# A change to a kernel

A Trainium2 kernel in raw Bass. Each change is traced through the code before it is run; then its result is given, and at the end why.

## The inputs

From the reference program:

~~~python
kernel_name = 'mk_xattn_ffn_d1_seqx_r8_465f9f'
~~~

The reference program's inputs, by name, type and shape:

~~~text
x: float32 [32, 64, 512]
ctx_4096: float32 [32, 64, 512]
L0_xattn_Wq: float32 [512, 4096]
L0_xattn_bq: float32 [4096]
L0_xattn_Wkv: float32 [512, 2048]
L0_xattn_bkv: float32 [2048]
L0_xattn_Wo: float32 [4096, 512]
L0_xattn_bo: float32 [512]
L0_ffn_router_w: float32 [8, 512]
L0_ffn_router_b: float32 [8]
L0_ffn_A: float32 [8, 16, 512]
L0_ffn_Bm: float32 [8, 512, 16]
~~~

## The kernel

This version passes the check below. Parts that the changes do not touch are left out, as marked.

~~~python
from contextlib import ExitStack
from itertools import count
import concourse.bass as bass
import concourse.mybir as mybir
F32 = mybir.dt.float32
F32R = mybir.dt.float32r
ACT = mybir.ActivationFunctionType
ALU = mybir.AluOpType
AX = mybir.AxisListType.X
P = 128
B, L, D = 32, 64, 512
NH, NKV, HD = 32, 8, 128
G = NH // NKV
KC = D // P
TOK = B * L
TILES = TOK // P
UTOK = 512
UNITS = TOK // UTOK
NU = NKV * UNITS
DUOS = UNITS // 2
ND = NU // 2
UB = UTOK // L
PAIRS = UB // 2
QR = 32
UT = UTOK // P
# ... lines 26 to 31 left out
E, R = 8, 16
ER = E * R
FN = ER + E
ETILES = 8
EBATCHES = TILES // ETILES
ATT_SCALE = 1.0 / float(HD) ** 0.5
# ... lines 38 to 41 left out
LN_STEPS = 10
RING = 4
# ... lines 44 to 49 stand in the diff
USE_OF = {op: n for n, op in enumerate(OP_OF[k] for k in (1, 6, 2, 7, 4, 5, 3))}
BUF_OF = {0: 0, 1: 1, 2: 2, 3: 3, 5: 0, 4: 2, 6: 1}
# ... lines 52 to 58 stand in the diff
FIRST_HIGHS = [("c11", 0), ("c11", 1), ("c21", 0), ("c21", 1), ("c22", 0), ("c12", 0), ("c22", 1), ("c12", 1)]
FIRST_HIGH_AT = {name: n + 1 for n, name in enumerate(FIRST_HIGHS)}
FIRST_LOWS = [("c11", 0), ("c11", 1), ("c21", 0), ("c21", 1), ("c22", 0), ("c12", 0), ("c22", 1), ("c12", 1)]
FIRST_LOW_AT = {name: n + 1 for n, name in enumerate(FIRST_LOWS)}
PLACE = {"c11": (0, 0), "c12": (1, 0), "c21": (0, 2), "c22": (1, 2)}
# ... lines 64 to 82 left out
def start_order():
    late = [8, 12, 9, 13, 10, 14, 11, 15]
    early = [0, 4, 1, 5, 2, 6, 3, 7]
# ... lines 86 to 109 left out
    after = {("V", 0, 7): [("S", 8)], ("K", 0, 0, 0): [("S", 12)], ("K", 0, 0, 2): [("n", 8), ("n", 12)],
             ("V", 1, 3): [("n", 10), ("n", 14)],
             ("V", 2, 5): [("S", 0)], ("K", 2, 0, 0): [("S", 4)], ("K", 2, 1, 3): [("n", 0), ("n", 4)]}
    before = {}
# ... lines 114 to 121 left out
def build(nc, x, ctx_in, wq, bq, wkv, bkv, wo, bo, router_w, router_b, A, Bm, out, keys_dram, values_dram):
    ctx = ExitStack()
    with ctx:
# ... lines 125 to 151 left out
        oT_h, oT_l = (xo[:, 4 + i].rearrange("p s k n -> p (s k) n") for i in range(2))
# ... lines 153 to 160 left out
        kT = sb("kT", [P, UB, 2, L], F32R)
        v_raw = sb("v_raw", [P, PAIRS, HD])
        v_h, v_l = sb("v_h", [P, PAIRS, HD], F32R), sb("v_l", [P, PAIRS, HD], F32R)
        parts = sb("parts", [P, 7, D])
# ... lines 165 to 181 left out
        banks = ctx.enter_context(nc.psum_tensor("banks", [P, RING + 4, 512], F32))
        def choice(batch):
            tiles, rows = ({}, {})
# ... lines 185 to 193 left out
        ring, att, turn = banks[:, 0:RING, :], banks[:, RING:RING + 2, :], banks[:, RING + 2:RING + 4, :]
# ... lines 195 to 198 left out
        w_loaded, wo_loaded, k_loaded, v_loaded = sem("w_loaded"), sem("wo_loaded"), sem("k_loaded"), sem("v_loaded")
# ... lines 200 to 209 left out
        small_high, x_high, q_high, k_high = sem("small_high"), sem("x_high"), sem("q_high"), sem("k_high")
        diff_high, copied = sem("diff_high"), sem("copied")
        half_copied, exp_done = sem("half_copied"), sem("exp_done")
        max_swapped, sum_swapped = sem("max_swapped"), sem("sum_swapped")
        v_high, p_high, o_high = sem("v_high"), sem("p_high"), sem("o_high")
# ... lines 215 to 217 left out
        summed, y_added, combined, diff_step = sem("summed"), sem("y_added"), sem("combined"), sem("diff_step")
        s_added, s_turned, max_done, peak_done = sem("s_added"), sem("s_turned"), sem("max_done"), sem("peak_done")
        sum_done, total_done, inv_done, p_turned = sem("sum_done"), sem("total_done"), sem("inv_done"), sem("p_turned")
        o_low = sem("o_low")
# ... lines 222 to 226 left out
        p_low, q_low, diff_ready, diff_low = sem("p_low"), sem("q_low"), sem("diff_ready"), sem("diff_low")
# ... lines 228 to 260 left out
        kv_value, kv_free, stored = [], [], {}
        for m, name in enumerate(kv_order):
# ... lines 263 to 271 stand in the diff
        def chunk_of(part, c):
            return part[:, 2 * c:2 * c + 2, :].rearrange("p n q -> p (n q)")
        def out_rows_of(part, c, i):
            return part.rearrange("p h (c n i l) -> p c i n h l", c=2, i=2, l=L)[:, c, i]
# ... lines 276 to 299 left out
        def slot_of(name, r):
            if name == "c21":
                return parts[:, 4 if r == 0 else 5, :]
            return parts[:, {"x": (5, 6), "c11": (5, 6), "y": (2, 0), "w": (2, 0), "c12": (2, 0), "z": (1, 3),
# ... lines 304 to 322 stand in the diff
            return (w_block(0, 0), w_block(0, 1), s2, s3, s1, w_block(1, 1), s4)[op]
        EXPERT_BANKS = ((2, 3, 6), (7, 4, 2))
# ... lines 325 to 327 left out
        def expert_banks(batch):
            return [(bank, slice(3 * n, min(3 * n + 3, ETILES))) for n, bank in enumerate(EXPERT_BANKS[batch])]
        block = ctx.enter_context(nc.Block())
        @block.sync
        def _(sp):
# ... lines 333 to 360 left out
            def values_at(g, T, i):
                rows = values_dram[bass.ds(g * L, L), T * UB * HD:(T + 1) * UB * HD]
# ... lines 363 to 445 left out
            def duo(g, p):
                d = g * DUOS + p
                last_group = isinstance(g, int) and g == NKV - 1
                last = last_group and p == DUOS - 1
                def product(k):
                    return d * len(PROD) + PROD_AT[k, 1] + 1
# ... lines 452 to 490 left out
        def _(pool):
# ... lines 492 to 496 left out
            for e in range(E):
                last = nc.gpsimd.memset(rev[:, e:e + 1], float(E - e))
            last.then_inc(const_ready, 1)
            pool.wait_ge(const_ready, 2)
            def low(dst, src, high_part):
                return nc.gpsimd.tensor_tensor(dst, src, high_part.bitcast(F32), ALU.subtract)
# ... lines 503 to 510 left out
            def split_q(g, ops, first):
                for op in ops:
                    pool.wait_ge(w_high, QLOWS + g * OPS + USE_OF[op] + 1)
                    low(w_l[:, op], w_source(op, first), w_h[:, op]).then_inc(w_low, 1)
            def query_low(d, c, r):
                pool.wait_ge(q_high, d * 8 + high_at(d, c, r))
                low(q_place(qT_l, c, r), slot_of(c, r).rearrange("p (b l) -> p b l", l=L),
                    q_place(qT_h, c, r)).then_inc(q_low, 1)
            def shift(u, c):
                blocks = slice(c * D // QR, (c + 1) * D // QR)
                pool.wait_ge(peak_done, u * 2 + c + 1)
                nc.gpsimd.tensor_tensor(s[:, blocks, :], s[:, blocks, :],
                                        row_max[:, blocks].unsqueeze(2).broadcast_to([P, D // QR, QR]),
                                        ALU.subtract).then_inc(shifted, 1)
            def normalise(u, c):
                blocks = slice(c * D // QR, (c + 1) * D // QR)
                pool.wait_ge(inv_done, u * 2 + c + 1)
                nc.gpsimd.tensor_tensor(s[:, blocks, :], s[:, blocks, :],
                                        row_sum[:, blocks].unsqueeze(2).broadcast_to([P, D // QR, QR]),
                                        ALU.mult).then_inc(probs_ready, 1)
            def probs_low(u, c):
                pool.wait_ge(p_high, u * 2 + c + 1)
                low(chunk_of(pT_l, c), sT[:, c * D:(c + 1) * D], chunk_of(pT_h, c)).then_inc(p_low, 1)
            def keys_low(u):
                pool.wait_ge(k_high, u + 1)
                low(kT[:, :, 1, :], k_raw[:], kT[:, :, 0, :]).then_inc(k_low, 1)
# ... lines 537 to 610 left out
            def duo(g, p):
                d = g * DUOS + p
                last_group = isinstance(g, int) and g == NKV - 1
                split = p == 1 and not last_group
# ... lines 615 to 624 left out
                query_low(d, "c11", 1)
                query_low(d, "c21", 0)
                values_low(2 * d - 1)
                query_low(d, "c21", 1)
                normalise(2 * d - 1, 1)
# ... lines 630 to 657 stand in the diff
            split_wv(1)
            differences(0)
# ... lines 660 to 705 left out
        def _(act):
# ... lines 707 to 721 left out
            def split_q(g, ops, first):
                for op in ops:
                    if op in COMBOS:
                        act.wait_ge(combined, g * 4 + COMBOS[op])
                    else:
                        act.wait_ge(w_loaded, (STEPS + g) * 16)
                    high(w_h[:, op], w_source(op, first)).then_inc(w_high, 1)
# ... lines 729 to 752 left out
                act.dma_start(x_dram[duo, op], xo[:, op].rearrange("p s k n -> p (s k n)").bitcast(F32)).then_inc(block_stored[op], 16)
            def first_product(d, p, r):
# ... lines 755 to 761 stand in the diff
            def keys_high(u):
                act.wait_ge(k_loaded, u * 16 + 16)
                high(kT[:, :, 0, :], k_raw[:]).then_inc(k_high, 1)
            def probs_high(u, c):
                act.wait_ge(p_turned, u * 2 + c + 1)
                high(chunk_of(pT_h, c), sT[:, c * D:(c + 1) * D]).then_inc(p_high, 1)
# ... lines 768 to 779 stand in the diff
                    last = act.copy(dst[(q + 1) * QR:(q + 2) * QR, blocks], src[q * QR:(q + 1) * QR, blocks])
                return last
            def copy_half(u, c):
                act.wait_ge(scores_filled, u * 4 + 2 * c + 2)
                act.copy(half[L:P, c], att_s[L:P, :, 0, :])
                act.copy(half[0:L, c], att_s[0:L, :, 1, :]).then_inc(half_copied, 1)
            def swap_max(u, c):
                act.wait_ge(max_done, u * 2 + c + 1)
                swap(other, row_max, slice(c * D // QR, (c + 1) * D // QR)).then_inc(max_swapped, 1)
            def exponents(u, c):
                blocks = slice(c * D // QR, (c + 1) * D // QR)
                act.wait_ge(shifted, u * 2 + c + 1)
                nc.scalar.activation(s[:, blocks, :], s[:, blocks, :], ACT.Exp, scale=ATT_SCALE).then_inc(exp_done, 1)
            def swap_sum(u, c):
                act.wait_ge(sum_done, u * 2 + c + 1)
                swap(other, row_sum, slice(c * D // QR, (c + 1) * D // QR)).then_inc(sum_swapped, 1)
# ... lines 796 to 879 left out
            def duo(g, p):
                d = g * DUOS + p
                last_group = isinstance(g, int) and g == NKV - 1
                split, last = p == 1 and not last_group, p == 1 and last_group
                def wo_high_part(c):
                    if p == 1:
                        if c == 0:
                            act.wait_ge(out_filled, 2 * d * UT - 2 * UT)
# ... lines 888 to 890 left out
                keys_high(2 * d)
                first_product(d, p, 1)
                exponents(2 * d - 1, 0)
# ... lines 894 to 945 stand in the diff
                    tile_high(name)
# ... lines 947 to 1015 left out
        def _(dve):
            def low(dst, src, high_part):
                return nc.vector.tensor_tensor(dst, src, high_part.bitcast(F32), ALU.subtract)
            def tile_low(name):
# ... lines 1020 to 1032 left out
                else:
# ... lines 1034 to 1038 left out
                    low(xo[:, 6, 1, :, cols], src[:, 2:4, :], xo[:, 6, 0, :, cols]).then_inc(tile_emptied, 1)
            def keys_or_values(name):
# ... lines 1041 to 1050 left out
                else:
                    head = NH + chunk * KVH + name[3]
                    ins = nc.vector.tensor_scalar(parts[:, kv_slot[m], :], ring[:, start_slot(n), :], bias[:, head:head + 1],
                                                  None, ALU.add)
                ins.then_inc(ring_emptied, 1)
            def combine_w(g, what, first):
                s2, s1, s3, s4 = w_combos(first)
                if what == 1:
                    dve.wait_ge(w_loaded, (STEPS + g) * 16)
                    if first:
# ... lines 1061 to 1075 stand in the diff
                for t in range(t0, t0 + 4):
                    tile_stats(kind, t)
                ln_combine(kind, t0)
            def tile_stats(kind, t):
                if kind == "f":
                    dve.wait_ge(y_added, (NU - UNITS) * UT + t + 1)
                else:
                    dve.wait_ge(x_loaded[t], 16)
                nc.vector.bn_stats(stats[:, t, :], y[:, t, :]).then_inc(ln_step, 1)
            def ln_combine(kind, t0):
# ... lines 1086 to 1089 left out
                nc.vector.tensor_tensor(mean[:, four], mean_e, mean_o, ALU.add).then_inc(ln_step, 1)
                nc.vector.tensor_tensor(apart[:], mean_e, mean_o, ALU.subtract).then_inc(ln_step, 1)
                nc.vector.tensor_tensor(rstd[:, four], sq_e, sq_o, ALU.add).then_inc(ln_step, 1)
# ... lines 1093 to 1095 left out
                nc.vector.tensor_scalar(rstd[:, four], rstd[:, four], 1.0 / D, LN_EPS, ALU.mult,
                                        ALU.add).then_inc(ln_step, 1)
                dve.wait_ge(ln_step, done + 10)
                nc.vector.scalar_tensor_tensor(out=rstd[:, four], in0=apart[:], scalar=0.25, in1=rstd[:, four],
                                               op0=ALU.mult, op1=ALU.add).then_inc(var_ready, 1)
            def ln_tile(kind, t):
# ... lines 1102 to 1106 left out
                if kind == "f" and t < 2:
                    dve.wait_ge((k_low, wo_low)[t], (NU, (STEPS + NKV) * KC)[t])
                nc.vector.tensor_scalar(xn_tail[n % 2] if kind == "f" else xn[:, n % 2, :], y[:, t, :],
                                        mean[:, t:t + 1], rstd[:, t:t + 1],
# ... lines 1111 to 1117 stand in the diff
                if not isinstance(d, int) or d > 0:
                    dve.wait_ge(q_low, d * 8 - 8 + low_at(d - 1, name, r))
            def y_sum(d, p, r):
                dve.wait_ge(copied, d * 2 + r + 1)
                slot_free(d, "c12", r)
                nc.vector.tensor_tensor(slot_of("y", r), product_of(d, p, 6, r), slot_of("x", r), ALU.add).then_inc(summed, 1)
            def z_sum(g, d, p, r):
# ... lines 1125 to 1128 left out
                nc.vector.tensor_tensor(slot_of("z", r), product_of(d, p, 7, r), slot_of("y", r), ALU.add).then_inc(summed, 1)
            def w_sum(d, p, r):
                made(d, "z", r)
                nc.vector.tensor_tensor(slot_of("w", r), product_of(d, p, 5, r), slot_of("y", r), ALU.add).then_inc(summed, 1)
            def query_sum(d, p, c, r):
                k, what = {"c11": (2, "x"), "c21": (4, "z"), "c22": (5, "z"), "c12": (3, "w")}[c]
                if c == "c21" and r == 0:
                    slot_free(d, "c21", 0)
                elif c == "c21":
                    dve.wait_ge(q_low, d * 8 + low_at(d, "c11", 0))
                made(d, {"c11": "y", "c21": "z", "c22": "c21", "c12": "w"}[c], r)
                nc.vector.scalar_tensor_tensor(out=slot_of(c, r), in0=product_of(d, p, k, r), scalar=q_bias(c, r),
                                               in1=slot_of(what, r), op0=ALU.add, op1=ALU.add).then_inc(summed, 1)
            def s_add(u, c):
                cols = slice(c * D, (c + 1) * D)
                dve.wait_ge(half_copied, u * 2 + c + 1)
                if not isinstance(u, int) or u > 0:
                    dve.wait_ge(p_low, u * 2 - 1 + c)
                whole = sT[:, cols].rearrange("p (n q) -> p n q", n=2)
                nc.vector.tensor_tensor(whole[0:L], att_s[0:L, :, 0, :], half[L:P, c], ALU.add)
                nc.vector.tensor_tensor(whole[L:P], att_s[L:P, :, 1, :], half[0:L, c], ALU.add).then_inc(s_added, 1)
            def s_max(u, c):
                cols, blocks = slice(c * D, (c + 1) * D), slice(c * D // QR, (c + 1) * D // QR)
                dve.wait_ge(s_added, u * 2 + c + 1)
                nc.vector.transpose(low_or_x[:, cols], sT[:, cols]).then_inc(s_turned, 1)
                dve.wait_ge(s_turned, u * 2 + c + 1)
                nc.vector.tensor_reduce(row_max[:, blocks], s[:, blocks, :], AX, ALU.max).then_inc(max_done, 1)
            def s_peak(u, c):
                blocks = slice(c * D // QR, (c + 1) * D // QR)
                dve.wait_ge(max_swapped, u * 2 + c + 1)
                nc.vector.tensor_tensor(row_max[:, blocks], row_max[:, blocks], other[:, blocks],
                                        ALU.max).then_inc(peak_done, 1)
            def s_sum(u, c):
                blocks = slice(c * D // QR, (c + 1) * D // QR)
                dve.wait_ge(exp_done, u * 2 + c + 1)
                nc.vector.tensor_reduce(row_sum[:, blocks], s[:, blocks, :], AX, ALU.add).then_inc(sum_done, 1)
            def s_inverse(u, c):
                blocks = slice(c * D // QR, (c + 1) * D // QR)
                dve.wait_ge(sum_swapped, u * 2 + c + 1)
                nc.vector.tensor_tensor(row_sum[:, blocks], row_sum[:, blocks], other[:, blocks],
                                        ALU.add).then_inc(total_done, 1)
                dve.wait_ge(total_done, u * 2 + c + 1)
                nc.vector.reciprocal(row_sum[:, blocks], row_sum[:, blocks]).then_inc(inv_done, 1)
            def p_turn(u, c):
                cols = slice(c * D, (c + 1) * D)
                dve.wait_ge(probs_ready, u * 2 + c + 1)
                nc.vector.transpose(sT[:, cols], low_or_x[:, cols]).then_inc(p_turned, 1)
            def add_out(u, T, i, slot):
# ... lines 1177 to 1185 stand in the diff
                dve.wait_ge(bias_ready, 1)
                dve.wait_ge(kv_stored[2], stored[2])
# ... lines 1188 to 1190 left out
                query_sum(0, 0, "c11", 0)
# ... lines 1192 to 1237 left out
                query_sum(1, 1, "c22", 1)
                s_inverse(1, 0)
                output_low(0, 1, 0)
                query_sum(1, 1, "c12", 0)
                s_sum(1, 1)
                p_turn(1, 0)
# ... lines 1244 to 1251 stand in the diff
                s_max(2, 0)
                output_low(1, 0, 0)
                output_low(1, 0, 1)
                s_add(2, 1)
                s_peak(2, 0)
                s_max(2, 1)
                combine_w(1, 1, False)
                combine_w(1, 2, False)
                s_peak(2, 1)
# ... lines 1261 to 1288 stand in the diff
                s_peak(2 * d - 1, 0)
                y_sum(d, p, 0)
                s_max(2 * d - 1, 1)
                y_sum(d, p, 1)
                s_sum(2 * d - 1, 0)
# ... lines 1294 to 1355 stand in the diff
            def chain(ins):
                ins.then_inc(router_step, 1)
# ... lines 1358 to 1360 left out
            def first_max(batch, values, peak, sel):
                tiles, rows, _ = choice(batch)
                mark, top = tiles["mark"], rows["top"]
                chain(nc.vector.tensor_reduce(rows[peak], tiles[values], AX, ALU.max))
                if peak == "m2":
                    nc.vector.tensor_tensor(rows["diff"], rows["m2"], rows["m1"], ALU.subtract).then_inc(gate_diff, 1)
# ... lines 1367 to 1370 left out
            def router_choice(batch):
                tiles = choice(batch)[0]
                dve.wait_ge(experts_filled, (batch + 1) * ETILES)
                for bank, ts in expert_banks(batch):
                    n = ts.stop - ts.start
                    last = nc.vector.tensor_tensor(tiles["lg"][:, ts, :], expert_mem[:, bank, 0:n, ER:FN],
# ... lines 1377 to 1383 left out
            def router_gates(batch):
                tiles, rows, both = choice(batch)
# ... lines 1386 to 1409 left out
            for name in start_vector_order(START):
# ... lines 1411 to 1415 left out
                elif kind == "bias":
                    dve.wait_ge(ring_filled, n + 1)
                    nc.vector.tensor_copy(bias[:], ring[:, start_slot(n), 0:NH + NKV]).then_inc(ring_emptied, 1)
# ... lines 1419 to 1437 left out
            for name in VECTOR_TAIL:
                kind, n = name[0], pos.get(name)
                if kind == "O":
                    u, i = NU - 2 + name[1] // UT, name[1] % UT
                    t = (u % UNITS) * UT + i
                    dve.wait_ge(out_filled, u * UT + i + 1)
                    nc.vector.tensor_tensor(y[:, t, :], banks[:, tail_slot[name], :], y[:, t, :], ALU.add).then_inc(y_added, 1)
                elif kind == "e":
                    dve.wait_ge(ring_filled, n + 1)
                    nc.vector.tensor_tensor(y[:, name[1], :], banks[:, tail_slot[name], :], y[:, name[1], :],
                                            ALU.add).then_inc(ring_emptied, 1)
# ... lines 1449 to 1455 stand in the diff
                    s_peak(NU - 1, name[1] - 2)
                elif kind == "sum":
                    s_sum(NU - 1, name[1] - 2)
                elif kind == "inv":
                    s_inverse(NU - 1, name[1] - 2)
# ... lines 1461 to 1473 left out
                elif kind == "A":
                    dve.wait_ge(small_high, n_small["A"])
                    low(fw_l[:, :, 0:ER], banks[:, tail_slot[name], :].rearrange("p (c n) -> p c n", c=KC), fw_h[:, :, 0:ER]).then_inc(ring_emptied, 1)
                elif kind == "router":
                    dve.wait_ge(small_high, n_small["router"])
                    low(fw_l[:, :, ER:FN], banks[:, tail_slot[name], 0:KC * E].rearrange("p (c n) -> p c n", c=KC), fw_h[:, :, ER:FN]).then_inc(ring_emptied, 1)
                elif kind == "Bm":
                    dve.wait_ge(small_high, n_small["Bm"])
                    low(bm_l, banks[:, tail_slot[name], :], bm_h).then_inc(ring_emptied, 1)
# ... lines 1483 to 1493 left out
        def _(pe):
            mm = nc.tensor.matmul
# ... lines 1496 to 1514 left out
            def turn_columns(dst, src, width=P):
                rows = src.shape[0]
                for c in range(KC):
                    last = nc.tensor.transpose(dst[:, c * width:(c + 1) * width], src[:, c * P:(c + 1) * P],
# ... lines 1519 to 1533 left out
            def values(name):
# ... lines 1535 to 1540 left out
                for c in range(KC):
# ... lines 1542 to 1545 left out
                    last = passes(ring[:, start_slot(n), :], (tokens_h[:, c], tokens_l[:, c]), (wv_h[:, c, :], wv_l[:, c, :]),
                                  c == 0, c == KC - 1)
                last.then_inc(ring_filled, 1)
            def keys(name):
# ... lines 1550 to 1552 left out
                for c in range(KC):
                    if b == 0 and k == 0:
                        pe.wait_ge(wo_low, step * KC + c + 1)
                    last = passes(ring[:, start_slot(n), :], (wo_h[:, c, cols], wo_l[:, c, cols]),
                                  (cT[b][0][:, c, :], cT[b][1][:, c, :]), c == 0, c == KC - 1)
                last.then_inc(ring_filled, 1)
# ... lines 1559 to 1561 left out
            def product(g, p, k, r):
                d, op, n = g * DUOS + p, OP_OF[k], PROD_AT[k, r]
                first, second = isinstance(d, int) and d == 0, isinstance(d, int) and d == 1
                buf = op if first else BUF_OF[op]
                if r == 0:
                    if not first:
                        pe.wait_ge(block_loaded[buf], d * 32 if op >= XBUFS else d * 16 if op == 3 else d * 32 - 16)
                    if p == 0:
                        pe.wait_ge(w_low, QLOWS + g * OPS + USE_OF[op] + 1)
# ... lines 1571 to 1576 stand in the diff
                    pe.wait_ge(ring_emptied, FIRST_UNIT - RING + 1 + n)
                elif second:
# ... lines 1579 to 1585 stand in the diff
                last.then_inc(prod_filled, 1)
            def out_project(u, slot, i):
                pe.wait_ge(o_low, u * 4 + 2 + i // 2 * 2)
                tok = slice(i * P, (i + 1) * P)
                for h in range(G):
                    last = passes(ring[:, slot, :], (oT_h[:, h, tok], oT_l[:, h, tok]),
                                  (wo_h[:, h, :], wo_l[:, h, :]), h == 0, h == G - 1)
                last.then_inc(out_filled, 1)
            def scores(d, k, c):
                u = 2 * d + k
                pe.wait_ge(q_low, d * 8 + max(low_at(d, name, r) for name in (("c12", "c22") if k else ("c11", "c21")) for r in range(2)))
                pe.wait_ge(k_low, u + 1)
                if not isinstance(u, int) or u > 0 or c > 0:
                    pe.wait_ge(s_added, u * 2 + c)
                if k == 0 and c == 0 and not opening_duo(d):
                    pe.wait_ge(o_low, (2 * d - 2) * 4 + 2)
                for b in range(4 * c, 4 * c + 4):
                    dst = att_s[:, b // 2 % 2, b % 2, :]
                    q_h, q_l = (q[:, k, b].rearrange("p h l -> p (h l)") for q in (qT_h, qT_l))
                    mm(dst, kT[:, b].rearrange("p i l -> p (i l)"), q_h, start=True, stop=False)
# ... lines 1606 to 1617 stand in the diff
                elif isinstance(u, int) and u == NU - 1 and c == 0:
                    pe.wait_ge(o_low, u * 4 - 2)
                elif not isinstance(u, int) or u > 0 or c > 0:
                    pe.wait_ge(o_low, u * 4 + 2 * c)
                else:
                    pe.wait_ge(tile_emptied, tile_no["x", 7] + 1)
                for n in range(2 * c, 2 * c + 2):
# ... lines 1625 to 1640 stand in the diff
                product(0, 0, 6, 0)
                product(0, 0, 6, 1)
# ... lines 1643 to 1686 left out
                scores(1, 1, 1)
            def duo(g, p):
                d = g * DUOS + p
                product(g, p, 1, 0)
# ... lines 1691 to 1702 stand in the diff
                product(g, p, 5, 1)
                product(g, p, 3, 0)
                if p == 1:
# ... lines 1706 to 1718 stand in the diff
                out(d, p, 6)
                out(d, p, 7)
                scores(d, 1, 1)
            def down(t):
                batch = t // ETILES
                bank, place = expert_place(t)
                if t in (0, 3):
                    pe.wait_ge(o_low, (NU - 2) * UT + 2 + bank - 2 + 1)
                elif t in (6, 8):
                    pe.wait_ge(o_low, NU * 4)
# ... lines 1729 to 1736 left out
                for c in range(KC):
                    last = passes(expert_mem[:, bank, place, :], (f_h[:, c, :], f_l[:, c, :]),
                                  (fw_h[:, c, :], fw_l[:, c, :]), c == 0, c == KC - 1)
                last.then_inc(experts_filled, 1)
            def turn_products(batch):
                for c in range(2):
# ... lines 1743 to 1745 left out
                    for t in range(4 * c, 4 * c + 4):
                        last = nc.tensor.transpose(banks[:, tail_slot[name], (t % 4) * P:(t % 4 + 1) * P], hw[:, t, :], ident[:])
                    last.then_inc(ring_filled, 1)
# ... lines 1749 to 1757 left out
            for name in START:
                kind, n = name[0], pos.get(name)
                if kind == "bias":
                    rows = NH + NKV
# ... lines 1762 to 1827 left out
~~~

## The check

Each version is built for the chip and then run in the instruction-level simulator with its race detector on. The run must end, and the outputs must be finite and agree with the reference within bounds. A version can fail by a data race, a semaphore race, a deadlock, NaN or inf, wrong values, a read of memory that it has not written, or a refusal by the build. The simulator fills memory that was never written with NaN and refuses most reads of bytes that still belong to an earlier tile. The race detector takes semaphore waits and drains, with what follows from them, as order. Queue order serves between TensorE's matmuls and transposes, except in the row-tile case below; on another engine it does not order a compute instruction's write after an earlier compute instruction's read, whatever the distance. It also counts as data races, when nothing orders them, two engines on one PSUM bank and 32-partition quadrant, reads included; two matmuls from different row tiles of one tiling mode into one bank and quadrant; and two Pool instructions in which different Q7 cores both read or both write the same 16 partitions, the cores being counted from each operand's start partition. A wait on an engine's compute instruction covers its earlier compute instructions. Most reads of SBUF or PSUM bytes last written under another tensor's name are refused, padding included.

## Change 1, to the kernel above

~~~diff
--- before.py
+++ after.py
@@ -44,6 +44,8 @@
 XBUFS = 4
 OPS = 7
 DUO_TASKS = 2 * OPS + 2 * UT
+OUT_SLOTS = (2, 3, 1, 0, 0, 1, 2, 3)
+PV_SLOTS = (2, 3)
 PROD = [(k, r) for k in (1, 6, 2, 7, 4, 5, 3) for r in range(2)]
 PROD_AT = {name: n for n, name in enumerate(PROD)}
 OP_OF = {1: 0, 2: 1, 6: 2, 7: 3, 5: 4, 4: 5, 3: 6}
@@ -52,7 +54,7 @@
 SUMS = [("y", 0), ("y", 1), ("c11", 0), ("c11", 1), ("z", 0), ("z", 1), ("c21", 0), ("c21", 1), ("w", 0), ("c22", 0),
         ("w", 1), ("c22", 1), ("c12", 0), ("c12", 1)]
 SUM_AT = {name: n + 1 for n, name in enumerate(SUMS)}
-HIGHS = [("c11", 0), ("c11", 1), ("c21", 0), ("c21", 1), ("c22", 0), ("c12", 0), ("c12", 1), ("c22", 1)]
+HIGHS = [("c11", 0), ("c11", 1), ("c21", 0), ("c21", 1), ("c22", 0), ("c12", 0), ("c22", 1), ("c12", 1)]
 HIGH_AT = {name: n + 1 for n, name in enumerate(HIGHS)}
 LOWS = [("c11", 0), ("c11", 1), ("c21", 0), ("c21", 1), ("c22", 0), ("c12", 0), ("c22", 1), ("c12", 1)]
 LOW_AT = {name: n + 1 for n, name in enumerate(LOWS)}
@@ -263,9 +265,11 @@
             kv_free.append(stored.get(kv_slot[m], 0))
             stored[kv_slot[m]] = kv_free[m] + (32 if name[0] == "V" else 16)
             kv_value.append(stored[kv_slot[m]])
-        def value_place(u, c, i, early=False):
-            if early and c == 0:
+        def value_place(u, c, i, d=None, k=None):
+            if d is not None and k == 0 and c == 0:
                 return att[:, i, :]
+            if d is not None and k == 1 and c == 1:
+                return ring[:, PV_SLOTS[i], :]
             if isinstance(u, int) and u == NU - 2 and c == 1:
                 return ring[:, 2 + i, :]
             return turn[:, i, :]
@@ -304,19 +308,19 @@
                              "c22": (1, 3)}[name][r], :]
         def start_slot(n):
             return (n - FIRST_UNIT) % RING
-        def product_slot(p, k, r):
-            return (DUO_TASKS * p + PROD_AT[k, r]) % RING
-        def out_slot(p, j):
-            return (DUO_TASKS * p + len(PROD) + j) % RING
         def opening_duo(d):
             return isinstance(d, int) and d < DUOS
+        def product_slot(d, p, k, r):
+            return ((DUO_TASKS * p if opening_duo(d) else 0) + PROD_AT[k, r]) % RING
+        def out_slot(d, p, j):
+            return (DUO_TASKS * p + len(PROD) + j) % RING if opening_duo(d) else OUT_SLOTS[j]
         def high_at(d, c, r):
             return (FIRST_HIGH_AT if isinstance(d, int) and d == 0 else HIGH_AT)[c, r]
         def low_at(d, c, r):
             return (FIRST_LOW_AT if isinstance(d, int) and d == 0 else LOW_AT)[c, r]
         def w_combos(first):
             memory = (low_or_x[:, 0:D], low_or_x[:, D:2 * D], sT[:, 0:D], sT[:, D:2 * D]) if first else (
-                parts[:, 0, :], parts[:, 4, :], parts[:, 1, :], parts[:, 3, :])
+                parts[:, 2, :], parts[:, 4, :], parts[:, 1, :], parts[:, 3, :])
             return [m.rearrange("p (k n) -> p k n", k=2) for m in memory]
         def w_source(op, first):
             s2, s1, s3, s4 = w_combos(first)
@@ -630,28 +634,32 @@
                 probs_low(2 * d - 1, 0)
                 probs_low(2 * d - 1, 1)
                 query_low(d, "c22", 0)
+                shift(2 * d, 0)
                 query_low(d, "c12", 0)
                 query_low(d, "c22", 1)
-                shift(2 * d, 0)
-                query_low(d, "c12", 1)
-                keys_low(2 * d + 1)
-                shift(2 * d, 1)
-                normalise(2 * d, 0)
                 if split:
                     split_q(g + 1, [0], False)
+                normalise(2 * d, 0)
+                probs_low(2 * d, 0)
+                keys_low(2 * d + 1)
+                query_low(d, "c12", 1)
+                shift(2 * d, 1)
+                if split:
+                    split_q(g + 1, [2], False)
                 values_low(2 * d)
-                probs_low(2 * d, 0)
+                if split:
+                    split_q(g + 1, [1], False)
                 normalise(2 * d, 1)
                 if split:
-                    split_q(g + 1, [2, 1], False)
+                    split_q(g + 1, [3], False)
                 probs_low(2 * d, 1)
                 if split:
-                    split_q(g + 1, [3], False)
+                    split_q(g + 1, [5], False)
                 if p == 1 and last_group:
                     root("f", 0)
                 shift(2 * d + 1, 0)
                 if split:
-                    split_q(g + 1, [5, 4, 6], False)
+                    split_q(g + 1, [4, 6], False)
             split_wo(0, range(KC))
             root("x", 8)
             root("x", 12)
@@ -755,7 +763,7 @@
                 act.wait_ge(prod_filled, d * len(PROD) + PROD_AT[1, r] + 1)
                 if not isinstance(d, int) or d > 0:
                     act.wait_ge(q_low, d * 8 - 4)
-                act.copy(slot_of("x", r), ring[:, product_slot(p, 1, r), :]).then_inc(copied, 1)
+                act.copy(slot_of("x", r), ring[:, product_slot(d, p, 1, r), :]).then_inc(copied, 1)
             def query_high(d, c, r):
                 act.wait_ge(summed, d * len(SUMS) + SUM_AT[c, r])
                 high(q_place(qT_h, c, r), slot_of(c, r).rearrange("p (b l) -> p b l", l=L)).then_inc(q_high, 1)
@@ -768,12 +776,12 @@
             def values_high(u):
                 act.wait_ge(v_loaded, u * 32 + 32)
                 high(v_h[:], v_raw[:]).then_inc(v_high, 1)
-            def output_high(u, c, i, early=False):
+            def output_high(u, c, i, d=None, k=None):
                 act.wait_ge(o_filled, u * 4 + 2 * c + i + 1)
                 if i == 0 and (not isinstance(u, int) or u > 0):
                     act.wait_ge(out_filled, u * UT - UT + 2 * c + 2)
                 high(out_rows_of(oT_h, c, i),
-                     value_place(u, c, i, early).rearrange("p (n h l) -> p n h l", n=2, l=L)).then_inc(o_high, 1)
+                     value_place(u, c, i, d, k).rearrange("p (n h l) -> p n h l", n=2, l=L)).then_inc(o_high, 1)
             def swap(dst, src, blocks):
                 for q in (0, 2):
                     act.copy(dst[q * QR:(q + 1) * QR, blocks], src[(q + 1) * QR:(q + 2) * QR, blocks])
@@ -894,52 +902,54 @@
                 wo_high_part(1)
                 swap_max(2 * d - 1, 1)
                 wo_high_part(2)
-                output_high(2 * d - 2, 0, 0, True)
-                output_high(2 * d - 2, 0, 1, True)
                 query_high(d, "c11", 0)
                 swap_sum(2 * d - 1, 0)
                 wo_high_part(3)
                 query_high(d, "c11", 1)
                 exponents(2 * d - 1, 1)
+                output_high(2 * d - 2, 0, 0, d, 0)
+                output_high(2 * d - 2, 0, 1, d, 0)
+                output_high(2 * d - 2, 1, 0, d, 0)
+                output_high(2 * d - 2, 1, 1, d, 0)
                 swap_sum(2 * d - 1, 1)
-                output_high(2 * d - 2, 1, 0, True)
                 query_high(d, "c21", 0)
-                output_high(2 * d - 2, 1, 1, True)
                 values_high(2 * d - 1)
                 query_high(d, "c21", 1)
                 query_high(d, "c22", 0)
                 probs_high(2 * d - 1, 0)
                 copy_half(2 * d, 0)
+                query_high(d, "c12", 0)
+                query_high(d, "c22", 1)
+                probs_high(2 * d - 1, 1)
+                swap_max(2 * d, 0)
                 if split:
                     split_q(g + 1, [0], False)
-                probs_high(2 * d - 1, 1)
-                query_high(d, "c12", 0)
+                exponents(2 * d, 0)
+                swap_sum(2 * d, 0)
+                output_high(2 * d - 1, 0, 0, d, 1)
+                output_high(2 * d - 1, 0, 1, d, 1)
+                output_high(2 * d - 1, 1, 0, d, 1)
+                output_high(2 * d - 1, 1, 1, d, 1)
+                probs_high(2 * d, 0)
+                keys_high(2 * d + 1)
+                copy_half(2 * d, 1)
                 query_high(d, "c12", 1)
-                copy_half(2 * d, 1)
-                swap_max(2 * d, 0)
-                query_high(d, "c22", 1)
-                output_high(2 * d - 1, 0, 0)
-                output_high(2 * d - 1, 0, 1)
                 swap_max(2 * d, 1)
-                exponents(2 * d, 0)
-                keys_high(2 * d + 1)
-                output_high(2 * d - 1, 1, 0)
-                output_high(2 * d - 1, 1, 1)
-                swap_sum(2 * d, 0)
-                exponents(2 * d, 1)
+                copy_half(2 * d + 1, 0)
                 if split:
                     split_q(g + 1, [2], False)
+                exponents(2 * d, 1)
+                swap_sum(2 * d, 1)
                 values_high(2 * d)
-                swap_sum(2 * d, 1)
-                probs_high(2 * d, 0)
-                copy_half(2 * d + 1, 0)
-                if split:
-                    split_q(g + 1, [1, 3, 5, 4, 6], False)
-                probs_high(2 * d, 1)
                 if not last:
                     copy_half(2 * d + 1, 1)
+                if split:
+                    split_q(g + 1, [1, 3, 5], False)
                 if not last:
                     swap_max(2 * d + 1, 0)
+                probs_high(2 * d, 1)
+                if split:
+                    split_q(g + 1, [4, 6], False)
             for name in START:
                 n = pos.get(name)
                 if name[0] in "cx":
@@ -1061,15 +1071,19 @@
                         dve.wait_ge(diff_low, 8)
                         dve.wait_ge(tile_filled, tile_no["x", 7] + 1)
                     else:
-                        dve.wait_ge(q_low, 16 * g)
+                        dve.wait_ge(q_low, 16 * g - 8 + LOW_AT["c21", 0])
                     ins = nc.vector.tensor_tensor(s1, w_block(1, 0), w_block(1, 1), ALU.add)
                 elif what == 2:
                     dve.wait_ge(combined, 4 * g + 1)
+                    if not first:
+                        dve.wait_ge(q_low, 16 * g - 8 + LOW_AT["c12", 0])
                     ins = nc.vector.tensor_tensor(s2, s1, w_block(0, 0), ALU.subtract)
                 elif what == 3:
                     ins = nc.vector.tensor_tensor(s3, w_block(0, 0), w_block(1, 0), ALU.subtract)
                 else:
                     dve.wait_ge(combined, 4 * g + 2)
+                    if not first:
+                        dve.wait_ge(q_low, 16 * g - 8 + LOW_AT["c22", 1])
                     ins = nc.vector.tensor_tensor(s4, w_block(0, 1), s2, ALU.subtract)
                 ins.then_inc(combined, 1)
             def ln_stats(kind, t0):
@@ -1111,7 +1125,7 @@
                                         ALU.subtract, ALU.mult).then_inc(xn_ready, 1)
             def product_of(d, p, k, r):
                 dve.wait_ge(prod_filled, d * len(PROD) + PROD_AT[k, r] + 1)
-                return ring[:, product_slot(p, k, r), :]
+                return ring[:, product_slot(d, p, k, r), :]
             def made(d, name, r):
                 dve.wait_ge(summed, d * len(SUMS) + SUM_AT[name, r])
             def slot_free(d, name, r):
@@ -1177,9 +1191,9 @@
                 t = T * UT + i
                 dve.wait_ge(out_filled, u * UT + i + 1)
                 nc.vector.tensor_tensor(y[:, t, :], ring[:, slot, :], y[:, t, :], ALU.add).then_inc(y_added, 1)
-            def output_low(u, c, i, early=False):
+            def output_low(u, c, i, d=None, k=None):
                 dve.wait_ge(o_high, u * 4 + 2 * c + i + 1)
-                low(out_rows_of(oT_l, c, i), value_place(u, c, i, early).rearrange("p (n h l) -> p n h l", n=2, l=L),
+                low(out_rows_of(oT_l, c, i), value_place(u, c, i, d, k).rearrange("p (n h l) -> p n h l", n=2, l=L),
                     out_rows_of(oT_h, c, i)).then_inc(o_low, 1)
             def opening():
                 nc.vector.tensor_copy(g_bias[:], bias[:, 0:G]).then_inc(bias_ready, 1)
@@ -1244,8 +1258,8 @@
                 output_low(0, 1, 1)
                 query_sum(1, 1, "c12", 1)
                 dve.wait_ge(resid_ready, TILES)
-                add_out(0, 0, 0, out_slot(1, 0))
-                add_out(0, 0, 1, out_slot(1, 1))
+                add_out(0, 0, 0, out_slot(1, 1, 0))
+                add_out(0, 0, 1, out_slot(1, 1, 1))
                 s_inverse(1, 1)
                 s_add(2, 0)
                 p_turn(1, 1)
@@ -1261,28 +1275,28 @@
                 output_low(1, 1, 0)
                 s_sum(2, 0)
                 output_low(1, 1, 1)
-                add_out(0, 0, 2, out_slot(1, 2))
+                add_out(0, 0, 2, out_slot(1, 1, 2))
                 s_inverse(2, 0)
                 combine_w(1, 3, False)
                 s_sum(2, 1)
                 p_turn(2, 0)
-                add_out(0, 0, 3, out_slot(1, 3))
-                add_out(1, 1, 0, out_slot(1, 4))
-                add_out(1, 1, 1, out_slot(1, 5))
+                add_out(0, 0, 3, out_slot(1, 1, 3))
+                add_out(1, 1, 0, out_slot(1, 1, 4))
+                add_out(1, 1, 1, out_slot(1, 1, 5))
                 s_inverse(2, 1)
                 s_add(3, 0)
                 p_turn(2, 1)
-                add_out(1, 1, 2, out_slot(1, 6))
+                add_out(1, 1, 2, out_slot(1, 1, 6))
                 combine_w(1, 4, False)
                 s_max(3, 0)
-                add_out(1, 1, 3, out_slot(1, 7))
+                add_out(1, 1, 3, out_slot(1, 1, 7))
                 s_add(3, 1)
             def duo(g, p):
                 d = g * DUOS + p
                 last_group = isinstance(g, int) and g == NKV - 1
                 split, last = p == 1 and not last_group, p == 1 and last_group
                 def add(j):
-                    add_out(2 * d - 2 + j // UT, (2 * p + 2) % UNITS + j // UT, j % UT, out_slot(p, j))
+                    add_out(2 * d - 2 + j // UT, (2 * p + 2) % UNITS + j // UT, j % UT, out_slot(d, p, j))
                 if p == 0:
                     nc.vector.tensor_copy(g_bias[:], bias[:, bass.ds(g * G, G)]).then_inc(bias_ready, 1)
                     dve.wait_ge(bias_ready, g + 1)
@@ -1294,62 +1308,64 @@
                 s_peak(2 * d - 1, 1)
                 query_sum(d, p, "c11", 0)
                 query_sum(d, p, "c11", 1)
-                output_low(2 * d - 2, 0, 0, True)
-                output_low(2 * d - 2, 0, 1, True)
                 s_inverse(2 * d - 1, 0)
                 z_sum(g, d, p, 0)
                 z_sum(g, d, p, 1)
                 s_sum(2 * d - 1, 1)
                 query_sum(d, p, "c21", 0)
+                output_low(2 * d - 2, 0, 0, d, 0)
+                output_low(2 * d - 2, 0, 1, d, 0)
                 query_sum(d, p, "c21", 1)
-                p_turn(2 * d - 1, 0)
                 w_sum(d, p, 0)
                 query_sum(d, p, "c22", 0)
+                p_turn(2 * d - 1, 0)
                 w_sum(d, p, 1)
-                output_low(2 * d - 2, 1, 0, True)
+                output_low(2 * d - 2, 1, 0, d, 0)
                 query_sum(d, p, "c22", 1)
                 s_inverse(2 * d - 1, 1)
+                output_low(2 * d - 2, 1, 1, d, 0)
+                query_sum(d, p, "c12", 0)
+                p_turn(2 * d - 1, 1)
                 add(0)
-                output_low(2 * d - 2, 1, 1, True)
-                p_turn(2 * d - 1, 1)
-                query_sum(d, p, "c12", 0)
                 s_add(2 * d, 0)
-                query_sum(d, p, "c12", 1)
                 s_max(2 * d, 0)
                 add(1)
+                s_peak(2 * d, 0)
+                add(2)
+                s_sum(2 * d, 0)
+                add(3)
+                s_inverse(2 * d, 0)
+                output_low(2 * d - 1, 0, 0, d, 1)
+                output_low(2 * d - 1, 0, 1, d, 1)
+                p_turn(2 * d, 0)
+                query_sum(d, p, "c12", 1)
+                output_low(2 * d - 1, 1, 0, d, 1)
+                output_low(2 * d - 1, 1, 1, d, 1)
                 s_add(2 * d, 1)
-                s_peak(2 * d, 0)
                 s_max(2 * d, 1)
-                output_low(2 * d - 1, 0, 0)
-                output_low(2 * d - 1, 0, 1)
-                add(2)
-                s_peak(2 * d, 1)
-                s_sum(2 * d, 0)
                 if split:
                     combine_w(g + 1, 1, False)
-                output_low(2 * d - 1, 1, 0)
-                add(3)
-                if split:
                     combine_w(g + 1, 2, False)
-                s_inverse(2 * d, 0)
-                output_low(2 * d - 1, 1, 1)
+                add(4)
+                s_peak(2 * d, 1)
+                s_add(2 * d + 1, 0)
+                add(5)
                 s_sum(2 * d, 1)
-                p_turn(2 * d, 0)
                 if split:
                     combine_w(g + 1, 3, False)
-                add(4)
-                add(5)
                 if last:
-                    ln_stats("f", 0)
-                s_inverse(2 * d, 1)
-                if split:
-                    combine_w(g + 1, 4, False)
-                s_add(2 * d + 1, 0)
-                p_turn(2 * d, 1)
+                    for t in range(4):
+                        tile_stats("f", t)
+                    ln_combine("f", 0)
                 if not last:
                     add(6)
                     s_max(2 * d + 1, 0)
+                s_inverse(2 * d, 1)
+                if not last:
                     add(7)
+                if split:
+                    combine_w(g + 1, 4, False)
+                p_turn(2 * d, 1)
                 if not last:
                     s_add(2 * d + 1, 1)
             steps = count(1)
@@ -1449,7 +1465,7 @@
                 elif kind == "sadd":
                     s_add(NU - 1, 1)
                 elif kind == "y":
-                    add_out(NU - 3, 1, name[1] - UT, out_slot(1, name[1]))
+                    add_out(NU - 3, 1, name[1] - UT, out_slot(ND - 1, 1, name[1]))
                 elif kind == "max":
                     s_max(NU - 1, name[1] - 2)
                 elif kind == "peak":
@@ -1571,6 +1587,8 @@
                 before = {6: None, 1: None, 2: "x", 7: "y", 4: "c11", 5: "z", 3: "c21"}[k]
                 if before == "x":
                     pe.wait_ge(copied, d * 2 + r + 1)
+                elif (k, r) == (3, 1) and not opening_duo(d):
+                    pe.wait_ge(y_added, d * 8 - 8 + 3)
                 elif before is not None:
                     pe.wait_ge(summed, d * len(SUMS) + SUM_AT[before, r])
                 elif first:
@@ -1579,7 +1597,7 @@
                     pe.wait_ge(summed, SUM_AT["c22" if k == 1 else "c12", r])
                 else:
                     pe.wait_ge(y_added, d * 8 - 16 + UT + n + 1)
-                rows, slot = slice(r * HD, (r + 1) * HD), product_slot(p, k, r)
+                rows, slot = slice(r * HD, (r + 1) * HD), product_slot(d, p, k, r)
                 for c in range(2):
                     last = passes(ring[:, slot, :], (w_h[:, op, c, rows], w_l[:, op, c, rows]),
                                   (xo[:, buf, 0, c, :], xo[:, buf, 1, c, :]), c == 0, c == 1)
@@ -1606,12 +1624,14 @@
                     last = mm(dst, kT[:, b].rearrange("p i l -> p (i l)"), q_l, start=False, stop=True)
                     if b % 2:
                         last.then_inc(scores_filled, 1)
-            def outputs(u, c, early=False):
+            def outputs(u, c, d=None, k=None):
                 pe.wait_ge(v_low, u + 1)
                 pe.wait_ge(p_low, u * 2 + c + 1)
-                if early and c == 0:
+                if d is not None and k == 0 and c == 0:
                     pe.wait_ge(s_added, u * 2 + 4)
-                elif early:
+                elif d is not None and k == 1 and c == 1:
+                    pe.wait_ge(y_added, d * 8 - 8 + 2)
+                elif d is not None:
                     pe.wait_ge(o_low, u * 4)
                 elif isinstance(u, int) and u == NU - 2 and c == 1:
                     pe.wait_ge(y_added, (NU - 2) * UT)
@@ -1625,16 +1645,23 @@
                     for v, p in ((v_h, pT_h), (v_l, pT_h), (v_h, pT_l)):
                         for i in range(2):
                             keys_of = slice(i * L, (i + 1) * L)
-                            last = mm(value_place(u, c, i, early)[:, n % 2 * G * L:(n % 2 + 1) * G * L], v[keys_of, n, :], p[keys_of, n, :],
+                            last = mm(value_place(u, c, i, d, k)[:, n % 2 * G * L:(n % 2 + 1) * G * L], v[keys_of, n, :], p[keys_of, n, :],
                                       start=p is pT_h and v is v_h, stop=p is pT_l)
                             if n % 2 and p is pT_l:
                                 last.then_inc(o_filled, 1)
             def out(d, p, j):
-                if j < 4:
+                if opening_duo(d) and j < 4:
                     pe.wait_ge(summed, d * len(SUMS) + SUM_AT[("c22", "c12")[j // 2], j % 2])
+                elif opening_duo(d):
+                    pe.wait_ge(y_added, d * 8 - 8 + j - 4 + 1)
+                elif j in (0, 1, 2, 3, 5):
+                    name, r = {0: ("c22", 0), 1: ("c22", 1), 2: ("c21", 1), 3: ("c12", 0), 5: ("c12", 1)}[j]
+                    pe.wait_ge(summed, d * len(SUMS) + SUM_AT[name, r])
+                elif j == 4:
+                    pe.wait_ge(y_added, d * 8 - 8 + 4)
                 else:
-                    pe.wait_ge(y_added, d * 8 - 8 + j - 4 + 1)
-                out_project(2 * d - 2 + j // UT, out_slot(p, j), j % UT)
+                    pe.wait_ge(o_low, (2 * d - 1) * 4 + 3 + j - 6)
+                out_project(2 * d - 2 + j // UT, out_slot(d, p, j), j % UT)
             def opening():
                 product(0, 0, 1, 0)
                 product(0, 0, 1, 1)
@@ -1691,12 +1718,12 @@
                 product(g, p, 1, 1)
                 product(g, p, 6, 0)
                 product(g, p, 6, 1)
-                outputs(2 * d - 2, 0, True)
-                outputs(2 * d - 2, 1, True)
                 product(g, p, 2, 0)
                 product(g, p, 2, 1)
                 product(g, p, 7, 0)
                 product(g, p, 7, 1)
+                outputs(2 * d - 2, 0, d, 0)
+                outputs(2 * d - 2, 1, d, 0)
                 product(g, p, 4, 0)
                 product(g, p, 4, 1)
                 product(g, p, 5, 0)
@@ -1706,13 +1733,13 @@
                     pe.wait_ge(wo_low, (STEPS + g) * KC + KC)
                 out(d, p, 0)
                 scores(d, 0, 0)
-                product(g, p, 3, 1)
                 out(d, p, 1)
-                scores(d, 0, 1)
-                outputs(2 * d - 1, 0)
                 out(d, p, 2)
                 out(d, p, 3)
-                outputs(2 * d - 1, 1)
+                outputs(2 * d - 1, 0, d, 1)
+                outputs(2 * d - 1, 1, d, 1)
+                product(g, p, 3, 1)
+                scores(d, 0, 1)
                 out(d, p, 4)
                 out(d, p, 5)
                 scores(d, 1, 0)
~~~

### Trace

1. Hunks in order.
   - New `OUT_SLOTS`, `PV_SLOTS`.
   - `HIGHS` swaps its last two names.
   - `value_place` takes `d, k`: att for (k=0, c=0), ring banks 2 and 3 for (k=1, c=1).
   - `product_slot`/`out_slot` depend on `d`; `s2` moves from parts 0 to parts 2.
   - Pool, ACT and DVE duo bodies are reordered.
   - `combine_w` waits on finer `q_low` counts.
   - `product` gains a `(3,1)` wait; `outputs` and `out` get new waits; the PE duo is reordered.
   - The opening and tail calls pass `d`.

2. Constants: UNITS=4, DUOS=2, UT=4, DUO_TASKS=22, so the opening duos are d=0 and 1. For d>=2 the product slots are 0,1,2,3 repeating: (4,1)→1, (5,0)→2, (5,1)→3, (3,0)→0, (3,1)→1.

3. Does each ring reuse wait for its last reader?
   - out0 and out1 (slots 2, 3) wait c22 r=0 and r=1, the last readers of product 5.
   - out2 (slot 1) waits c21 r=1, the reader of (4,1).
   - out3 (slot 0) waits c12 r=0.
   - `outputs(2d-1,1)` in ring 2, 3 waits `d * 8 - 8 + 2`, that is add(0) and add(1).
   - Product (3,1) waits +3, add(2).
   - out4 waits +4, add(3); out5 waits c12 r=1.
   - out6 and out7 wait `o_low` at (2d-1)*4+3 and +4, the two lows of that chunk.
   - The next duo's products n=0..3 wait `d * 8 - 16 + UT + n + 1`, add(4+n). For d=2 the opening's out4..7 sit at (36+j)%4 = 0..3, the same slots.
   
   The ring closes.

4. Banks att and turn. `outputs(2d-2,0)` waits `s_added` 4d, all of unit 2d-1, before writing att. `scores(d,0,0)` waits `o_low` (2d-2)*4+2. Turn users wait `o_low` u*4, every earlier unit. ACT and DVE readers are chained by `o_high`. No bank conflict shows.

5. Do pT and V survive until PE has read them? DVE runs `output_low(2d-1, 0, 1, d, 1)` before `p_turn(2d, 0)`, so `p_turned` implies that `outputs(2d-1,0)` ended. `p_turn(2d-1,0)` and `p_turn(2d-1,1)` likewise follow the lows of 2d-2. `values_high(2d)` follows `output_high(2d-1,1,1)`, and `values_high(2d-1)` follows that of 2d-2. These orders hold.

6. Combos. For g+1 the base is 16(g+1)-8 = 8d with p=1. s1 in parts 4 waits c21 r=0. s2 in parts 2 waits c12 r=0 (6), which also covers c22 r=0 (5) for s3 in parts 1. s4 in parts 3 waits 7. The Pool order c22 0, c12 0, c22 1, c12 1 matches `LOWS`, and the ACT order in the duo matches the new `HIGHS`. The next y in parts 2 needs product (6,0), which waits `w_low` of op 2, a consumer of s2; `combine_w` 4 reads s2 too, and ACT waits for its `combined` count in `split_q` of op 6, before the `copied` that y waits for. This closes.

7. oT: `output_high(2d-1,0,0)` waits `out_filled` (2d-2)*4+2 (out0, out1) and chunk 1 waits +4 (out2, out3). PE issues all four before `outputs(2d-1,0)`, so there is no cycle.

8. Cycle search on the middle. PE `product(3,1)` needs add(2), which follows `s_peak(2d,0)` on DVE. That needs `swap_max(2d,0)`, which needs `scores(d,0,0)`, issued earlier on PE. ACT `exponents(2d,0)` needs Pool `shift(2d,0)`, before `query_low` c12 0. Pool `normalise(2d,0)` needs `s_inverse(2d,0)`, after add(3), and out3 needs only c12 r=0. No cycle is visible.

9. kT has one buffer, `kT = sb("kT", [P, UB, 2, L], F32R)`. `scores(d,0,1)` reads blocks 4..7, both halves, of unit 2d. `keys_high(2d+1)` rewrites all eight blocks with `high(kT[:, :, 0, :], k_raw[:])`, and its only own wait is `k_loaded`. What keeps the write behind the read?
   - Before the change, `copy_half(2d, 1)` stood ahead of `keys_high(2d + 1)` on ACT. It waits `scores_filled` u*4+4, every score of unit 2d.
   - Now ACT runs `probs_high(2d, 0)`, `keys_high(2d + 1)`, `copy_half(2d, 1)`. That wait has gone behind the write.

10. Can an earlier ACT wait stand in? The latest are `o_filled` for `outputs(2d-1,1)` and `p_turned` 4d+1.
    - PE order is `outputs(2d-1,1)`, `product(3,1)`, `scores(d,0,1)`. The `o_filled` wait therefore covers nothing of the scores.
    - `p_turn(2d,0)` on DVE stands before `query_sum` c12 1 and before `s_add(2d,1)`, the first DVE instruction that depends on those scores.
    - `copy_half(2d,0)` waits only 4u+2, chunk 0.
    - `query_high` c12 1, which would cover product (3,1), is now after `keys_high` too.

    No printed ACT wait covers the read.

11. Could `k_loaded` carry it? The sync engine's lines are left out. The load refills `k_raw`, whose printed readers are `keys_high` and `keys_low` of unit 2d, and those end before the scores even start. Its `product(k)` helper counts `prod_filled`, at most through (3,1), which precedes `scores(d,0,1)`. Nothing printed ties `k_loaded` to `scores_filled`.

12. With d=2: unit 4, `scores(2,0,1)` reads kT blocks 4..7 while `keys_high(5)` may write them. The Trainium skill calls the engines parallel processors that synchronize only through semaphores, and unsynced concurrent access to one memory a real hazard. `keys_low(2d+1)` on Pool waits only `k_high` and inherits the same gap on half 1. Overwritten keys would also spoil values, but the unordered access comes first.

13. Weighing: ring, turn, pT, V, oT and combo reuse close. The kT rewrite lost its visible order in every non-opening duo. A data race is the forecast, with doubt only for the unprinted wait ahead of the key load.

Verdict before the run: it fails with a data race (chance of passing: 20 in 100).

### Result

The version failed with a data race.

~~~text
RaceCondition: Single-core race (core 0)
WRITE(kT) without proper synchronization with prior op READ(kT) which is PE instruction #1473, but this WRITE is only synchronized with PE instructions through #1465.
Prior Instruction I-6327 :  PE Matmult out=[dt.float32@banks_set+2048:[[4096, 128], [1, 256]]] in=[dt.float32r@qT_l_set+1024:[[4096, 128], [1, 256]], dt.float32r@kT_set+512:[[1024, 128], [1, 128]]] start_tensor_calc=False stop_tensor_calc=True tile_size=(128, 128) tile_position=(0, 0) 
Current Instruction I-1882 : ACT Activation wait:S[k_loaded]>=R[Activation_tmp_1879] out=[dt.float32r@kT_set:[[1024, 128], [128, 8], [1, 64]]] in=[dt.float32@k_raw_set:[[512, 128], [1, 512]], 0, 1, 0] func=ActivationFunctionType.Copy  update:S[k_high]++1
~~~

## Trying a fix

Step 9 found this fault: `I-1882` is `keys_high(2 * d + 1)` with only its `k_loaded` wait, and PE #1473 is a `scores(d, 0, 1)` matmul reading `kT` from offset 512, block 4. Order stops at #1465. `copy_half(2 * d, 1)` must again precede the write.

~~~diff
--- before.py
+++ after.py
@@ -932,6 +932,6 @@
                 output_high(2 * d - 1, 1, 1, d, 1)
                 probs_high(2 * d, 0)
+                copy_half(2 * d, 1)
                 keys_high(2 * d + 1)
-                copy_half(2 * d, 1)
                 query_high(d, "c12", 1)
                 swap_max(2 * d, 1)
~~~

The wait in `copy_half(2 * d, 1)` covers every score of unit 2d before either half of `kT` is rewritten, since `keys_low` follows `k_high`. `scores(d, 0, 1)` needs `k_low` only for unit 2d and no `c12` r=1 low, so the later key write closes no cycle. The other printed reuse orders hold. The remaining risk is a second fault that the first one hid, perhaps at the left-out opening or tail lines. Chance of passing: 84 in 100.

The patched version failed with a data race.

~~~text
RaceCondition: Single-core race (core 0)
READ(low_or_x) without proper synchronization with prior op WRITE(low_or_x) which is Activation instruction #292, but this READ is only synchronized with Activation instructions through #291.
Prior Instruction I-1922 : ACT TensorCopy wait:S[scores_filled]>=R[Activation_tmp_1919] out=[dt.float32@low_or_x_set+66048:[[1024, 64], [1, 512]]] in=[dt.float32@banks_set+264192:[[4096, 64], [512, 2], [1, 256]]] 
Current Instruction I-970 :  PL TensorTensor wait:S[inv_done]>=R[Pool_tmp_963] out=[dt.float32@low_or_x_set+512:[[1024, 128], [1, 512]]] in=[dt.float32@low_or_x_set+512:[[1024, 128], [1, 512]], dt.float32@row_sum_set+16:[[32, 128], [1, 16], [0, 32]]] op=AluOpType.mult  update:S[probs_ready]++1
~~~

### A second try, on top of the first

The first fault, on `kT`, is gone; another now shows. I-1922, ACT #292, writes `low_or_x` at partition 64, column 512, so `half` likely aliases it and this is `copy_half` with c=1. I-970 is Pool's `normalise` on the same columns. The lines fit `copy_half(2 * d + 1, 1)` and `normalise(2 * d, 1)`: just before them stand `values_high(2 * d)`, #291, and `values_low(2 * d)`. The scores wait only for `s_add(2 * d + 1, 0)`, which precedes `p_turn(2 * d, 1)`. The change moved the copy ahead of `probs_high(2 * d, 1)`, whose `p_turned` wait held it. The repair must restore that order, but behind `split_q` of op 1, which Pool needs before `normalise(2 * d, 1)`. The other three printed duo copies follow the matching `probs_high`.

~~~diff
--- before.py
+++ after.py
@@ -942,6 +942,4 @@
                 swap_sum(2 * d, 1)
                 values_high(2 * d)
-                if not last:
-                    copy_half(2 * d + 1, 1)
                 if split:
                     split_q(g + 1, [1, 3, 5], False)
@@ -949,4 +947,6 @@
                     swap_max(2 * d + 1, 0)
                 probs_high(2 * d, 1)
+                if not last:
+                    copy_half(2 * d + 1, 1)
                 if split:
                     split_q(g + 1, [4, 6], False)
~~~

The `p_turned` wait now puts the copy after both `normalise(2 * d, 1)` and `p_turn(2 * d, 1)`. That turn needs `split_q` of op 1 and `combine_w` 4, neither of which needs the moved copy; `s_add(2 * d + 1, 1)` follows the turn, so no cycle appears. `keys_high` of the next duo still follows the copy. The remaining risk is another alias or wait in left-out lines. Chance of passing: 84 in 100.

The patched version passed the check.

The pass, not run on a chip, bears out that both moves together suffice. The first move was run alone and failed on `low_or_x`; the second was not run alone. Both faults are cured, and the early place of `copy_half(2 * d + 1, 1)` is given up. The second message bears out the alias of `half`, whose definition is left out; the pairing of #291 with `values_low` rests on left-out lines. "The scores wait only for" is wrong: `q_low` and `k_low` are waited on too. The first forecast's "other printed reuse orders hold" failed on `low_or_x`.

## Why change 1 failed

The rule comes from the check: semaphore waits and drains, with what follows from them, count as order. Before the change, two earlier ACT waits supplied it: `scores_filled` in `copy_half(2 * d, 1)` for the keys, and `p_turned` in `probs_high(2 * d, 1)` for `copy_half(2 * d + 1, 1)`. When one engine refills a buffer that another still uses, waits or drains, directly or through what follows from them, must put that last use before the write.

A chip could be harmed too: the Trainium skill (big-picture page) says engines synchronize only through semaphores and that unsynced access is a real hazard. New keys could enter old scores (not run).

The trace in hindsight. The forecast of a data race was right, and steps 9 and 10 decided it. The list of closed reuses in step 13 was not complete: no step follows `low_or_x`, where the second run found a fault. In the split duos that fault was worse than a race: Pool's `split_q` of op 1 waits for an ACT high part that stood behind the copy, so `normalise(2 * d, 1)` had to read what the copy had left.

One word in step 8 is too strong: out3 needs not only c12 r=0, since `out_project` also waits `o_low` at (2d-2)*4+4. DVE runs those lows before c12 r=0, so no cycle follows. Step 5 is too broad on one turn: `p_turn(2d-1,0)` follows only the chunk 0 lows of 2d-2, since both chunk 1 lows stand after it on DVE; its chunk of pT needs no more. Step 11 rested on left-out sync lines, and the first message settled that doubt. Step 12's d=2 is an example; the message names no duo. Its `keys_low` gap on half 1 is the same fault one engine on; in the patched version the `k_high` wait follows the restored `copy_half`.

To carry over. When a reorder puts a rewrite of a shared or single-buffered operand such as kT or `low_or_x` ahead of a wait on its queue, check what ordered the other engines' last use before the write, directly or through another engine, and whether something still does. Ask this for each moved write, not only for the first fault found.
